# A change to a kernel

A Trainium2 kernel in raw Bass. Each change is traced through the code before it is run; then its result is given, and at the end why.

## The inputs

From the reference program:

~~~python
kernel_name = 'mk_gps_d1_gnn_r8_0a5db4'
~~~

The reference program's inputs, by name, type and shape:

~~~text
x: float32 [1250, 1024]
src: int32 [40000]
dst: int32 [40000]
L0_gnn_W_self0: float32 [1024, 1024]
L0_gnn_W_neigh0: float32 [1024, 1024]
L0_gnn_b0: float32 [1024]
L0_gnn_W_self1: float32 [1024, 1024]
L0_gnn_W_neigh1: float32 [1024, 1024]
L0_gnn_b1: float32 [1024]
L0_mix_Wq: float32 [1024, 1024]
L0_mix_Wk: float32 [1024, 1024]
L0_mix_Wv: float32 [1024, 1024]
L0_mix_proj: float32 [1024, 256]
L0_ffn_Wq: float32 [4, 1024, 1024]
L0_ffn_bq: float32 [4, 1024]
L0_ffn_Wk: float32 [4, 1024, 1024]
L0_ffn_bk: float32 [4, 1024]
L0_ffn_Wv: float32 [4, 1024, 1024]
L0_ffn_bv: float32 [4, 1024]
L0_ffn_Wg1: float32 [1024, 128]
L0_ffn_bg1: float32 [128]
L0_ffn_Wg2: float32 [128, 4]
L0_ffn_bg2: float32 [4]
L0_ffn_Wo: float32 [1024, 1024]
L0_ffn_bo: float32 [1024]
~~~

## The kernel

This version passes the check below. Parts that the changes do not touch are left out, as marked.

~~~python
import concourse.bass as bass
from concourse import mybir
from contextlib import ExitStack
class Count:
    def __init__(self):
        self.n, self.turn, self.per = 0, None, 0
    def add(self):
        self.n += 1
        return self.n if self.turn is None else self.turn * self.per + self.n
    def enter(self, turn, per):
        self.turn, self.per, self.start = turn, per, self.n
    def leave(self, turns):
        assert self.n - self.start == self.per, (self.n - self.start, self.per)
        self.turn, self.n = None, self.start + self.per * turns
def gps_layer_kernel(nc, x, src, dst, W_self0, W_neigh0, b0, W_self1, W_neigh1, b1,
                     mWq, mWk, mWv, proj, fWq, fbq, fWk, fbk, fWv, fbv, Wg1, bg1, Wg2, bg2,
                     Wo, bo, out, adj, base, y0hi, y0lo, s0T, x2d, qhi, qlo, khi, klo, vhi, vlo,
                     degrow):
    f32, f32r = mybir.dt.float32, mybir.dt.float32r
    bf16, f16, i32 = mybir.dt.bfloat16, mybir.dt.float16, mybir.dt.int32
    u32 = mybir.dt.uint32
    ALU, ACT, AX = mybir.AluOpType, mybir.ActivationFunctionType, mybir.AxisListType
    ds = bass.ds
    R, D = x.shape
    T = 125
    NT = R // T
    KB = D // 128
    E = src.shape[0]
    ET = E // T
    GE = 4
    NG = ET // GE
    RING = 4 * GE
    PF_ = proj.shape[1]
    PB = PF_ // 128
    DW = 32
    NW = -(-R // DW)
    AW = NW * DW
    KW = NT * DW
    NE = fWq.shape[0]
    H, HD = 16, 64
    WQ = 256
    NQ = D // WQ
    CH = [(0, 418), (418, 416), (834, 416)]
    CM = CH[0][1]
    HB = 4
    UN = 3 * NT
    LAG = 3
    SCORES_AT = [3 * t for t in range(NT)]
    ROWS_AT = [min(q + 3, UN - 1) for q in SCORES_AT]
    OUT_AT = [(4, 5, 7, 8, 10, 11), (4, 6, 7, 9, 10, 12), (5, 6, 8, 9, 10, 12)]
    OUT_STEPS = [(NT * (k + 1) - 1 + d, k, part) for k in range(3 * HB) for part, d in enumerate(OUT_AT[k % 3])]
    def output_steps(n, first, last):
        steps = [(k, part) for at_, k, part in OUT_STEPS if at_ == n or (last and n == HB * UN and at_ > n)]
        return steps + [(k - 3 * HB, part) for at_, k, part in OUT_STEPS if at_ - HB * UN == n and not first
                        and n < HB * UN]
    MG = [(0, 4), (4, 8), (8, NT)]
    SCH = [(0, 512), (512, 512), (1024, R - 1024)]
    SCALE = 0.125
    FAST_MAX = 4096.0
    assert R == NT * T and E == ET * T and ET == NG * GE and NW % 2 == 0
    ctx = ExitStack()
    with ctx:
        def sb(name, shape, dt=f32):
            return ctx.enter_context(nc.sbuf_tensor(name, shape, dt))
        def sem(name):
            return ctx.enter_context(nc.semaphore(name))
# ... lines 67 to 75 left out
        stat = sb("stat", [T, NT, 3])
        zcol = sb("zcol", [T, 2])
        qkvb = sb("qkvb", [128, 3 * KB])
        pooled = sb("pooled", [128, NT, KB])
# ... lines 80 to 88 left out
        ARENA = 208160
# ... lines 90 to 93 left out
        def at(name, shape, dt, offset):
            return nc.alloc_sbuf_tensor_at(name, shape, dt, offset=base_at + offset)
# ... lines 96 to 103 left out
        o += 32768
        G0 = o
        raw = at("raw", [NG, 2, GE * T], i32, D0)
        iotw = at("iotw", [128, NW], f32, D0 + 4000)
# ... lines 108 to 113 left out
        brow = at("brow", [1, 4, NW], f32, W0 + 22688)
        K0 = G0 + 77088
        slo = at("slo", [T, ET], f32, K0)
        key = at("key", [T, ET], f32, K0 + 1280)
# ... lines 118 to 120 left out
        bint = at("bint", [1, 2, NW], i32, K0 + 3616)
        adjr = at("adjr", [T, NT, AW], f32r, G0)
        ohs = at("ohs", [T, RING, 128], bf16, G0 + 61984)
        ohk = at("ohk", [T, RING, KW], bf16, G0 + 61984 + 256 * RING)
        degp = at("degp", [T, R], f32, D0)
        Mqh = at("Mqh", [128, KB, PF_], f32r, G0)
        Mql = at("Mql", [128, KB, PF_], f32r, G0 + 8192)
        Mkh = at("Mkh", [128, KB, PF_], f32r, G0 + 16384)
        Mkl = at("Mkl", [128, KB, PF_], f32r, G0 + 24576)
        L = G0 + 32768
        prh = at("prh", [128, KB, PF_], f32r, L)
        prl = at("prl", [128, KB, PF_], f32r, L + 8192)
        prf = at("prf", [128, KB, PF_], f32, L + 16384)
        xs = at("xs", [T, 2, D], f32, L + 24576)
        xn = at("xn", [T, 2, D], f32, L + 32768)
        xnh = [at(f"xnh{i}", [T, D], f32r, L + 4096 * i) for i in range(2)]
        xnl = [at(f"xnl{i}", [T, D], f32r, L + 8192 + 4096 * i) for i in range(2)]
        kph = at("kph", [T, 2, PF_], f32r, L + 16384)
        kpl = at("kpl", [T, 2, PF_], f32r, L + 18432)
        qph = at("qph", [128, PB, R], f32r, L)
        qpl = at("qpl", [128, PB, R], f32r, L + 10016)
        elm = at("elm", [128, 2, CM], f32, L + 20480)
        elf = at("elf", [128, 2, CM], f32, L + 40960)
        GTh = at("GTh", [128, KB, PF_], f32r, L + 24576)
        GTl = at("GTl", [128, KB, PF_], f32r, L + 32768)
        kvh = at("kvh", [128, PB, D], f32r, G0 + 16384)
        kvl = at("kvl", [128, PB, D], f32r, G0 + 24576)
        xr = at("xr", [T, 2, D], f32, G0)
        bt2 = at("bt2", [T, 2, 512], f32, G0 + 8192)
        b1B = at("b1B", [T, D], f32, G0 + 12288)
        y0t = [at(f"y0t{c}", [T, 4, WQ], f32, G0 + 51200 + 4096 * c) for c in range(2)]
        s0t = at("s0t", [128, 4, CM], f32, G0 + 51200)
        ot2 = [at(f"ot2{c}", [128, 4, CM], f32, G0 + 16384 + 6720 * c) for c in range(2)]
        y0sh = [at(f"y0sh{i}", [T, NT, 128], f32r, G0 + 51200 + 10240 * i) for i in range(2)]
        y0sl = [at(f"y0sl{i}", [T, NT, 128], f32r, G0 + 56320 + 10240 * i) for i in range(2)]
        s0c = at("s0c", [128, 2, CM], f32, G0 + 71744)
        zt = at("zt", [128, 2, CM], f32, G0 + 75104)
        deginvB = at("deginvB", [128, R], f32, D0)
        y1l = at("y1l", [T, NT, D], f32r, G0)
        bs = at("bs", [T, 4, WQ], f32, D0)
        adt = [at(f"adt{i}", [T, NT, 128], f32r, W0 + 5120 * i) for i in range(2)]
        b2 = at("b2", [T, 2, D], f32, W0 + 10240)
        x2s = at("x2s", [T, 2, D], f32, W0 + 18432)
        x2n = at("x2n", [T, 2, D], f32, W0 + 26624)
        V0 = G0 + 40960
        y1h = at("y1h", [T, NT, D], f32r, V0)
        wg1 = at("wg1", [128, KB, 128], f32, W0 + 34816)
        wg2 = at("wg2", [128, NE], f32, W0 + 38912)
        bgr = at("bgr", [1, 8], f32, W0 + 38944)
        bg1c = at("bg1c", [128, 1], f32, W0 + 38976)
        wst2 = at("wst2", [128, 2, 2, KB // 2, WQ], f32, G0)
        b3 = at("b3", [NE, 3, D], f32, V0)
        place = [[G0 + 5024 * b for b in (6, 7, 0, 1)]] + [[W0 + 5024 * (4 * k + b) for b in range(4)] for k in range(2)]
        place += [[G0 + 5024 * b for b in (2, 3, 4, 5)]]
        KH = [at(f"KH{i}", [128, R], f32r, place[i][0]) for i in range(HB)]
        QS = [at(f"QS{i}", [128, R], f32r, place[i][1]) for i in range(HB)]
        KM = [at(f"KM{i}", [HD + 2, R], f32r, place[i][2]) for i in range(HB)]
        QM = [at(f"QM{i}", [HD + 2, R], f32r, place[i][3]) for i in range(HB)]
        VS = [at(f"VS{i}", [T, NT, 2 * HD], f32r, V0 + 5120 * i) for i in range(2)]
        VL = [at(f"VL{i}", [T, NT, HD], f32r, V0 + 10240 + 2560 * i) for i in range(2)]
        EX = [at(f"EX{i}", [T, CM], f32, V0 + 15360 + 1696 * i) for i in range(3)]
        EH = [at(f"EH{i}", [T, CM], f32r, V0 + 20448 + 1696 * i) for i in range(4)]
        EL = [at(f"EL{i}", [T, CM], f32r, V0 + 27232 + 1696 * i) for i in range(4)]
        RB = at("RB", [HD, CM], f32, V0 + 34016)
        OB = [at(f"OB{i}", [128, CM], f32, V0 + 35712 + 1696 * i) for i in range(2)]
        MB = at("MB", [T, 2, HD + 2], f32r, V0 + 39104)
# ... lines 187 to 189 left out
        ps = ctx.enter_context(nc.psum_tensor("ps", [128, 8 * 512], f32))
        def bank(i, p=128, n=512, c=0):
            return ps[0:p, 512 * i + c:512 * i + c + n]
        names = ["Mq", "Mk", "GT", "QP", "KV", "NUM", "Y0", "S0", "HT", "Y1", "S1", "X2", "Q", "K", "V", "O"]
        tiles = [KB, KB, 4, PB * 3, 4 * PB, 2 * NT, 4 * NT, 3 * KB, 3 * KB, 4 * NT, 4 * NT, 2 * NT, 3 * KB, 3 * KB,
                 4 * NT, 4 * NT]
        split = {"Mq", "Mk", "GT", "KV", "Y0", "Y1", "Q", "K", "V"}
        N, HI, STORED = {}, {}, {}
# ... lines 198 to 207 left out
        ST_END = st
        ORDER = ["Mq", "Mk", "KV", "Y0", "S0", "Y1", "S1", "Q", "K", "V", "O"]
        SIZE = dict(zip(names, tiles))
        def slot_free(ph, u, i):
            k = ORDER.index(ph)
            before = 0 if k == 0 else N[ORDER[k - 1]] + SIZE[ORDER[k - 1]] * (3 + u) // 4
            same = N[ph] + SIZE[ph] * (1 + u) // 4
            if isinstance(i, int):
                return (before, same)[i]
            return i * (same - before) + before
# ... lines 218 to 221 left out
        WRDY = {k: 4 * i for i, k in enumerate(["Mq", "Mk", "Y0", "S0", "Y1", "S1", "Q", "K", "V", "O"])}
# ... lines 223 to 237 left out
        s_done = sem("s_done")
# ... lines 239 to 255 left out
        s_xn = sem("s_xn")
        s_xg = sem("s_xg")
        s_xh = sem("s_xh")
        s_xl = sem("s_xl")
        s_T = sem("s_T")
        s_Thi = sem("s_Thi")
        s_Tlo = sem("s_Tlo")
        s_kp = sem("s_kp")
        s_G = sem("s_G")
        s_elm = sem("s_elm")
        s_ele = sem("s_ele")
        s_elf = sem("s_elf")
        s_elh = sem("s_elh")
        s_ell = sem("s_ell")
        s_wt = sem("s_wt")
        s_wthi = sem("s_wthi")
        s_wtlo = sem("s_wtlo")
        s_z = sem("s_z")
        s_xr = [sem(f"s_xr{k}") for k in range(2)]
        s_bt = [sem(f"s_bt{k}") for k in range(2)]
        s_b1 = sem("s_b1")
        s_y0 = [sem(f"s_y0{k}") for k in range(2)]
        s_s0 = [sem(f"s_s0{k}") for k in range(2)]
        s_zt = sem("s_zt")
        s_hh = sem("s_hh")
        s_bs = [sem(f"s_bs{k}") for k in range(4)]
        s_at = [sem(f"s_at{k}") for k in range(2)]
        s_b2 = [sem(f"s_b2{k}") for k in range(2)]
        s_x2 = [sem(f"s_x2{k}") for k in range(2)]
        s_x2n = sem("s_x2n")
        s_pool = sem("s_pool")
        s_gmm = sem("s_gmm")
        s_ghid = sem("s_ghid")
        s_top = sem("s_top")
        s_gate = sem("s_gate")
        s_we_first = [sem(f"s_we_first{k}") for k in range(2)]
        s_qk = [sem(f"s_qk{k}") for k in range(HB)]
        s_qk_first = sem("s_qk_first")
# ... lines 294 to 310 left out
        block = ctx.enter_context(nc.Block())
        xt = x.rearrange("(t p) c -> t p c", p=T)
        def wait_apart(eng, sem_, value):
            eng.wait_ge(sem_, value)
            if not isinstance(value, int):
                eng.sem_inc(s_passed, 1)
        def load_qk(eng, h):
            k, rows = h % HB, slice(h * HD, (h + 1) * HD)
            for d_, a_ in ((KH[k][0:HD], khi), (KH[k][HD:128], khi), (QS[k][0:HD], qhi), (QS[k][HD:128], qlo),
                           (KM[k][0:HD], klo), (QM[k][0:HD], qhi)):
                eng.dma_start(d_.bitcast(f32), a_[rows, :]).then_inc(s_qk[k] if h else s_qk_first, 16)
        def low_written(i, n, last):
            if n % 3 == 2:
                return s_el[0], i * (HB * UN // 3) + (n // 3 + 1 + 1)
            if last and n // UN == HB - 1:
                q = n % UN
                return s_el[2], 2 * (q // 3) + q % 3 + 1
            return s_el[1], i * (2 * HB * UN // 3) + (2 * (n // 3) + n % 3 + 1 + 2)
        @block.sync
        def _(sp):
            for k in range(4):
                sp.sem_inc(s_st[k], 16)
            sp.dma_start(prf[:, :, :], proj.rearrange("(k p) n -> p k n", p=128)).then_inc(s_proj, 16)
            with nc.allow_non_contiguous_dma(reason="one small column layout"):
                sp.dma_start(b0c[:, :], b0.rearrange("(k p) -> p k", p=128)).then_inc(s_small, 16)
            for t in range(2 * NT):
                if t >= 2:
                    sp.wait_ge(s_xn if t < NT + 2 else s_xg, t - 1 if t < NT + 2 else t - 1 - NT)
                sp.dma_start(xs[:, t % 2, :], xt[t % NT, :, :]).then_inc(s_x[t % 2], 16)
                if t == 1:
                    sp.dma_start(raw[:, 0, :], src.rearrange("(p e) -> p e", p=NG)).then_inc(s_edges, 16)
                    sp.dma_start(raw[:, 1, :], dst.rearrange("(p e) -> p e", p=NG)).then_inc(s_edges, 16)
            sp.wait_ge(s_acc, N["KV"])
            sp.dma_start(b1B[:, :], b1.partition_broadcast(T)).then_inc(s_b1, 16)
            for t in range(NT + 1):
                if t < NT:
                    if t >= 2:
                        sp.wait_ge(s_done, 4 + N["NUM"] + 2 * (t - 1))
                    sp.dma_start(xr[:, t % 2, :], xt[t, :, :]).then_inc(s_xr[t % 2], 16)
                if t >= 1:
                    for c in range(2):
                        sp.wait_ge(s_done, 4 + N["NUM"] + 2 * (t - 1) + c + 1)
                        sp.dma_start(base[(t - 1) * T:t * T, 512 * c:512 * c + 512], bt2[:, c, :])\
                          .then_inc(s_bt[c], 16)
            def store_cols(ph, outs, tb):
                with sp.Fori(0, 2) as i:
                    for j in range(12):
                        u, b, c = j // 6, j // 3 % 2, j % 3
                        c0, cn = CH[c]
                        slot = (N[ph] + j) % 4
                        sp.wait_ge(s_done, i * 12 + (4 + N[ph] + j + 1))
                        for o_, t_ in zip(outs, tb):
                            dst_ = o_[ds(i * 512 + (2 * u + b) * 128, 128), c0:c0 + cn]
                            sp.dma_start(dst_, t_[:, slot, 0:cn]).then_inc(s_st[slot], 16)
            def store_rows(ph, outs, tb):
                with sp.Fori(0, 2) as i:
                    for j in range(2 * NT):
                        u, t = j // NT, j % NT
                        slot = (N[ph] + j) % 4
                        sp.wait_ge(s_done, i * (2 * NT) + (4 + N[ph] + j + 1))
                        for o_, t_ in zip(outs, tb):
                            sp.dma_start(o_[t * T:(t + 1) * T, ds(i * 512 + u * WQ, WQ)], t_[0:T, slot, 0:WQ])\
                              .then_inc(s_st[slot], 16)
            def stored(ph_next):
                for k in range(4):
                    sp.wait_ge(s_st[k], STORED[ph_next])
# ... lines 377 to 380 left out
            def load_y0(blk):
                for a_, d_ in zip(y0v, (y0sh, y0sl)):
                    sp.dma_start(d_[blk % 2][:, :, :].bitcast(f32), a_[:, :, blk * 128:(blk + 1) * 128])\
                      .then_inc(s_y0[blk % 2], 16)
# ... lines 385 to 387 left out
            for blk in range(KB):
                for c, (c0, cn) in enumerate(CH):
# ... lines 390 to 401 left out
                    if m == 5:
# ... lines 403 to 405 left out
                        with nc.allow_non_contiguous_dma(reason="one small column layout"):
                            sp.dma_start(deginv[:, :], degrow.rearrange("(t p) -> p t", p=T)).then_inc(s_row, 16)
            store_rows("S1", [base], [bs])
            stored("X2")
            sp.wait_ge(s_acc, N["X2"])
            sp.wait_ge(s_adj, 16 * NT)
            adv = adj.rearrange("(b p) d -> p b d", p=T)
            for t in range(NT + 1):
                if t < NT:
# ... lines 415 to 418 left out
                    if t >= 2:
                        sp.wait_ge(s_done, 4 + N["X2"] + 2 * (t - 1))
                    sp.dma_start(b2[:, t % 2, :], base[t * T:(t + 1) * T, :]).then_inc(s_b2[t % 2], 16)
                if t >= 1:
                    sp.wait_ge(s_done, 4 + N["X2"] + 2 * t)
# ... lines 424 to 437 left out
            def load_v(h):
                k, cols = h % 2, slice(h * HD, (h + 1) * HD)
                for d_, a_ in ((VS[k][:, :, 0:HD], vhi), (VL[k][:, :, :], vlo)):
                    sp.dma_start(d_.bitcast(f32), a_.rearrange("(s p) c -> p s c", p=T)[:, :, cols])\
                      .then_inc(s_v[k], 16)
# ... lines 443 to 462 left out
        def _(g):
            def mix_load(q, kh):
                wv = (mWq, mWk)[q // 4].rearrange("(k p) n -> p k n", p=128)
                g.dma_start(Wst[:, kh, :, :], wv[:, 4 * kh:4 * kh + 4, q % 4 * WQ:(q % 4 + 1) * WQ]).then_inc(s_w[kh], 16)
# ... lines 467 to 473 left out
            g.affine_select(out=ident[:, :], in_=ident[:, :], compare_op=ALU.not_equal, fill=1.0,
                            base=0, pattern=[[-1, 128]], channel_multiplier=1).then_inc(s_const, 1)
            imp = dict(allow_small_or_imprecise_dtypes=True)
            g.iota(iot[:, :], pattern=[[1, KW]], base=0, channel_multiplier=0, **imp).then_inc(s_const, 1)
            g.iota(tk[:, :], pattern=[[KW, NW]], base=0, channel_multiplier=0, **imp).then_inc(s_const, 1)
            g.iota(iotw[:, :], pattern=[[1, NW]], base=0, channel_multiplier=0, **imp).then_inc(s_const, 1)
            g.iota(iot4[:, :], pattern=[[1, NE]], base=0, channel_multiplier=0, **imp).then_inc(s_const, 1)
            g.iota(pcol[:, 0:1], pattern=[[0, 1]], base=NG, channel_multiplier=-1, **imp).then_inc(s_const, 1)
            g.iota(pcol[:, 1:2], pattern=[[0, 1]], base=1, channel_multiplier=1, **imp).then_inc(s_const, 1)
            gp = [1]
            def split_half(w, u, kh, hi_value):
                g.tensor_copy(Wh[u][:, 4 * kh:4 * kh + 4, :], w).then_inc(s_gp, 1)
                g.wait_ge(s_gp, hi_value)
                g.tensor_sub(Wl[u][:, 4 * kh:4 * kh + 4, :], w, Wh[u][:, 4 * kh:4 * kh + 4, :].bitcast(f32))\
                 .then_inc(s_wready, 1)
            def cols_(i, u):
                c0 = i * 512 + u * WQ
                return slice(c0, c0 + WQ) if isinstance(i, int) else ds(c0, WQ)
# ... lines 492 to 533 left out
            def expert_load(q, kh):
                wv = (fWq, fWk, fWv)[q // 4].rearrange("e (k p) n -> p e k n", p=128)
                for a, e in enumerate((e1, e2)):
                    g.dma_start(wst2[:, kh, a, :, :], wv[:, ds(e, 1), 4 * kh:4 * kh + 4, q % 4 * WQ:(q % 4 + 1) * WQ]
                                .rearrange("p e k n -> p (e k) n")).then_inc(s_we[kh], 16)
# ... lines 539 to 565 left out
            def exp_lows(i, hh):
                for q in range(UN):
                    n = hh * UN + q
                    if q % 3 < 2:
                        cn = CH[q // NT][1]
                        wait_apart(g, s_ex, i * (HB * UN) + (n + 1 + 2))
                        g.tensor_sub(EL[n % 4][:, 0:cn], EX[n % 3][:, 0:cn], EH[n % 4][:, 0:cn].bitcast(f32))\
                         .then_inc(s_el[1], 1)
# ... lines 574 to 581 left out
        def _(act):
# ... lines 583 to 597 left out
            def window_out(w, u):
                wait_apart(act, s_win, w + 1)
                act.copy(adjr[:, :, ds(w * DW, DW)].bitcast(f32),
                         bank(4 + u, T, KW).rearrange("p (b d) -> p b d", d=DW)).then_inc(s_winev, 1)
            def transposed_hi(t, m):
                for b in range(2):
                    act.wait_ge(s_T, m(b))
                    act.copy(XTh[:, 4 * b:4 * b + 4, t], bank(4 + b, 128, 4 * T).rearrange("p (k n) -> p k n", n=T))\
                       .then_inc(s_Thi, 1)
            def feature_exp(m, p, n_):
                act.wait_ge(s_elm, m + 1)
                act.activation(elm[0:p, m % 2, 0:n_], elm[0:p, m % 2, 0:n_], ACT.Exp).then_inc(s_ele, 1)
            def weights_hi(q):
                for kh in range(2):
                    act.wait_ge(s_w[kh], 16 * (q + 1))
                    if kh == 0 and q >= 2:
                        act.wait_ge(s_acc, 2 * (q - 1))
                    act.copy(Wh[q % 2][:, 4 * kh:4 * kh + 4, :], Wst[:, kh, :, :]).then_inc(s_whi, 1)
# ... lines 616 to 639 left out
            for j in range(4):
                act.copy(GTh[:, 2 * j:2 * j + 2, :].rearrange("p a n -> p (a n)"), bank(j)).then_inc(s_hi, 1)
            for j in range(PB * 3):
                c0, cn = CH[j % 3]
                feature_exp(NT + j, 128, cn)
                act.wait_ge(s_elf, NT + j + 1)
                act.copy(qph[:, j // 3, c0:c0 + cn], elf[:, (NT + j) % 2, 0:cn]).then_inc(s_elh, 1)
            for j in range(4):
                for b in range(4):
                    act.wait_ge(s_wt, 4 * j + b + 1)
                    if b == 0:
                        act.wait_ge(s_acc, slot_free("KV", j % 2, j // 2))
                    act.copy(Wh[j % 2][:, 2 * b:2 * b + 2, :].rearrange("p a n -> p (a n)"), bank(4 + b))\
                       .then_inc(s_wthi, 1)
                for b in range(PB):
                    m = PB * j + b
                    act.wait_ge(s_acc, N["KV"] + m + 1)
                    act.copy(kvh[:, b, j * WQ:(j + 1) * WQ], bank((N["KV"] + m) % 4, 128, WQ)).then_inc(s_hi, 1)
            for k in range(2):
                act.wait_ge(s_bt[k], 16 * NT)
            def y0_windows(i, j):
                if j in WIN_Y0:
                    k = WIN_Y0.index(j)
                    window_out(act.snap(i * len(WIN_Y0) + k), k % 2)
            highs("Y0", 2, 2 * NT, lambda i, j: y0t[0][0:T, (N["Y0"] + j) % 4, 0:WQ], p=T, cols=lambda j: WQ, uses=32,
                  after=y0_windows)
            act.wait_ge(s_done, 4 + N["S0"])
            for k in range(4):
                act.wait_ge(s_st[k], STORED["S0"])
            with act.Fori(0, 2) as i:
                for j in range(12):
                    slot, cn = (N["S0"] + j) % 4, CH[j % 3][1]
                    wait_apart(act, s_acc, i * 12 + (N["S0"] + j + 1))
                    wait_apart(act, s_st[slot], i * 48 + (STORED["S0"] + 16 * (j // 4)))
                    act.copy(s0t[:, slot, 0:cn], bank(slot, 128, cn)).then_inc(s_done, 1)
                    for k in WIN_S0[j]:
                        window_out(act.snap(i * NS0 + (2 * len(WIN_Y0) + k)), k % 2)
            for m in range(3 * KB):
# ... lines 678 to 683 left out
            with act.Fori(0, 2) as i:
                for j in range(2 * NT):
                    slot, u, t = (N["S1"] + j) % 4, j // NT, j % NT
                    act.wait_ge(s_st[slot], i * 80 + (STORED["S1"] + 16 * (j // 4)))
                    act.dma_start(bs[:, slot, :], base[t * T:(t + 1) * T, ds(i * 512 + u * WQ, WQ)])\
                       .then_inc(s_bs[slot], 16)
            for t in range(NT):
# ... lines 691 to 712 left out
            def maxima_rows(i, h1, grp):
                t0, t1 = MG[grp]
                act.wait_ge(s_mt, i * (HB * NT) + (h1 * NT + t1))
                act.copy(QM[h1 % HB][HD:HD + 2, t0 * T:t1 * T], ps[HD:HD + 2, 3584:3584 + (t1 - t0) * T])\
                   .then_inc(s_mr, 1)
            def output_hi(i, k):
                h, (c0, cn) = k // 3, CH[k % 3]
                rows = slice(HD * (h % 2), HD * (h % 2) + HD)
                blk = i * (HB // 2) + h // 2
                act.wait_ge(s_ob, i * (3 * HB) + (k + 1 + 2))
                act.activation(XTh[rows, ds(blk, 1), c0:c0 + cn].rearrange("p a n -> p (a n)"), OB[k % 2][rows, 0:cn],
                               ACT.Identity, bias=qkvb[rows, ds(blk + 2 * KB, 1)]).then_inc(s_ao, 1)
# ... lines 725 to 758 left out
        def _(dve):
# ... lines 760 to 764 left out
            def tick(ins):
                ins.then_inc(s_dve, 1)
                return own.add()
            def order(ins):
                dve.wait_ge(s_dve, tick(ins))
            def flat(a):
                return a.rearrange("p a n -> p (a n)")
# ... lines 772 to 780 left out
            def window_onehots(w):
                lo = dve.value_load(bint[0:1, 0, ds(w, 1)], min_val=0, max_val=NG - 1)
                cnt = dve.value_load(bint[0:1, 1, ds(w, 1)], min_val=1, max_val=NG)
                before = dve.snap(tot, min_val=0, max_val=NW * NG)
                dve.reg_mov(at_tile, lo * GE)
                tk_ = tk[0:T, ds(w, 1)]
                with dve.Fori(0, cnt) as k:
                    col = dve.snap(at_tile, min_val=0, max_val=ET - GE)
                    r = dve.snap(((before + k) & (RING // GE - 1)) * GE, min_val=0, max_val=RING - GE)
                    dve.wait_ge(s_ohfree, (before + k) + 1)
                    ohs_, ohk_ = ohs[:, ds(r, GE), :], ohk[:, ds(r, GE), :]
                    slo_, key_ = slo[:, ds(col, GE)], key[:, ds(col, GE)]
                    v_.tensor_tensor(ohs_, iot[0:T, 0:128].unsqueeze(1).to_broadcast([T, GE, 128]),
                                     slo_.unsqueeze(2).to_broadcast([T, GE, 128]), ALU.is_equal)
                    for m in range(GE):
                        ins = v_.tensor_scalar(ohk_[:, m, :], iot[0:T, :], tk_, key_[:, m:m + 1], ALU.add, ALU.is_equal)
                    ins.then_inc(s_oh, 1)
                    dve.reg_add(at_tile, at_tile, GE)
                dve.reg_add(tot, tot, cnt)
# ... lines 800 to 817 left out
            def normalise(t, src_, dst_, done):
# ... lines 819 to 825 left out
                order(v_.tensor_copy(mv[:, 1:2], mv[:, 0:1].bitcast(i32)))
                order(v_.tensor_scalar(mv[:, 2:3].bitcast(i32), mv[:, 1:2], -1.0, float(0x5F3759DF), ALU.mult, ALU.add))
                est = mv[:, 2:3]
                for step in range(3):
                    order(v_.tensor_scalar(mv[:, 3:4], est, est, var, ALU.mult, ALU.mult))
                    order(v_.tensor_scalar(mv[:, 4:5], mv[:, 3:4], -0.5, 1.5, ALU.mult, ALU.add))
                    new = rstd if step == 2 else mv[:, 5 + step:6 + step]
                    order(v_.tensor_mul(new, est, mv[:, 4:5]))
                    est = new
                v_.tensor_scalar(dst_, src_, mean, rstd, ALU.subtract, ALU.mult).then_inc(done, 1)
            def transposed_lo(t, m, sums=None, parts=(True, True)):
                for b in range(2):
                    a = bank(4 + b, 128, 4 * T).rearrange("p (k n) -> p k n", n=T)
                    if parts[0]:
                        dve.wait_ge(s_Thi, m(b))
                    if sums is not None and parts[0]:
                        tick(v_.tensor_reduce(pooled[:, sums, 4 * b:4 * b + 4], a, AX.X, ALU.add))
                    if parts[1]:
                        v_.tensor_sub(XTl[:, 4 * b:4 * b + 4, t], a, XTh[:, 4 * b:4 * b + 4, t].bitcast(f32))\
                          .then_inc(s_Tlo, 1)
            def feature(m, a, p, n_, full, hi_, lo_):
                s = m % 2
                dve.wait_ge(*full)
                v_.tensor_scalar(elm[0:p, s, 0:n_], a, 0.0, None, ALU.min).then_inc(s_elm, 1)
                dve.wait_ge(s_ele, m + 1)
                ins = v_.scalar_tensor_tensor(elf[0:p, s, 0:n_], a, 0.0, elm[0:p, s, 0:n_], ALU.max, ALU.add)
                ins.then_inc(s_elf, 1)
                dve.wait_ge(s_elh, m + 1)
                v_.tensor_sub(lo_, elf[0:p, s, 0:n_], hi_.bitcast(f32)).then_inc(s_ell, 1)
            def x_tile(t):
                dve.wait_ge(s_x[t % 2], 16 * (t // 2 + 1))
                if t >= 2:
                    dve.wait_ge(s_T, 2 * (t - 1))
                normalise(t, xs[:, t % 2, :], xn[:, t % 2, :], s_xn)
# ... lines 860 to 871 left out
            def edges(t):
# ... lines 873 to 879 left out
                elif t < NT - 1:
                    order(v_.scalar_tensor_tensor(bf_, sf, float(T * (t + 1)), bf_, ALU.is_ge, ALU.add))
                elif t == NT - 1:
                    v_.scalar_tensor_tensor(slf, bf_, -float(T), sf, ALU.mult, ALU.add).then_inc(s_idx, 1)
                    order(v_.scalar_tensor_tensor(kf, bf_, float(DW), df, ALU.mult, ALU.add))
                    v_.scalar_tensor_tensor(kf, hf, float(KW - DW), kf, ALU.mult, ALU.add).then_inc(s_idx, 1)
                else:
                    order(v_.tensor_reduce(gmm[:, 0:1], hf, AX.X, ALU.min))
                    order(v_.tensor_reduce(gmm[:, 1:2], hf, AX.X, ALU.max))
                    order(v_.tensor_scalar(cond[:, 0, :], iotw[0:NG, :], gmm[:, 0:1], None, ALU.is_ge))
                    order(v_.scalar_tensor_tensor(cond[:, 0, :], iotw[0:NG, :], gmm[:, 1:2], cond[:, 0, :],
                                                  ALU.is_le, ALU.mult))
                    for a in range(2):
                        v_.tensor_scalar(cond[:, 1 + a, :], cond[:, 0, :], pcol[0:NG, a:a + 1], None, ALU.mult)\
                          .then_inc(s_idx, 1)
            def edge_bounds():
                dve.wait_ge(s_idxT, 1)
                tick(v_.tensor_copy(slo[:, :].rearrange("e (p g) -> e g p", g=GE),
                                    bank(4, T, ET).rearrange("e (g p) -> e g p", g=GE)))
                dve.wait_ge(s_idxT, 2)
                tick(v_.tensor_copy(key[:, :].rearrange("e (p g) -> e g p", g=GE),
                                    bank(5, T, ET).rearrange("e (g p) -> e g p", g=GE)))
                dve.wait_ge(s_idxT, 3)
                for a in range(2):
                    v_.tensor_reduce(bnd[:, a:a + 1], bank(6, NW, NG, a * NG), AX.X, ALU.max).then_inc(s_idx, 1)
            def window_bounds():
                dve.wait_ge(s_idxT, 4)
                order(v_.tensor_scalar(brow[:, 0, :], bank(7, 1, NW), -1.0, float(NG), ALU.mult, ALU.add))
                order(v_.tensor_sub(brow[:, 1, :], bank(7, 1, NW, NW), brow[:, 0, :]))
                order(v_.tensor_scalar(brow[:, 2, :], brow[:, 0, :], float(NG - 1), None, ALU.min))
                order(v_.tensor_scalar(brow[:, 3, :], brow[:, 1, :], 1.0, None, ALU.max))
                v_.tensor_copy(bint[:, :, :], brow[:, 2:4, :]).then_inc(s_bnd, 1)
            for t in range(NT + 1):
                if t < NT:
# ... lines 914 to 918 left out
                    v_.tensor_scalar(xn[:, t % 2, :], xs[:, t % 2, :], stat[:, t, 0:1], stat[:, t, 2:3],
                                     ALU.subtract, ALU.mult).then_inc(s_xg, 1)
                if t >= 1:
                    m = t - 1
# ... lines 923 to 932 left out
                dve.wait_ge(s_elf, NT + j + 1)
                dve.sem_inc(s_done, 1)
                if j == 1:
                    edge_bounds()
                if j == 3:
                    window_bounds()
            for j in range(4):
                for b in range(4):
                    dve.wait_ge(s_wthi, 4 * j + b + 1)
                    v_.tensor_sub(flat(Wl[j % 2][:, 2 * b:2 * b + 2, :]), bank(4 + b),
                                  flat(Wh[j % 2][:, 2 * b:2 * b + 2, :]).bitcast(f32)).then_inc(s_wtlo, 1)
                for b in range(PB):
                    m = PB * j + b
                    dve.wait_ge(s_hi, HI["KV"] + m + 1)
                    v_.tensor_sub(kvl[:, b, j * WQ:(j + 1) * WQ], bank((N["KV"] + m) % 4, 128, WQ),
                                  kvh[:, b, j * WQ:(j + 1) * WQ].bitcast(f32)).then_inc(s_done, 1)
            dve.wait_ge(s_b1, 16)
            for t in range(NT):
                dve.wait_ge(s_xr[t % 2], 16 * (t // 2 + 1))
                order(v_.tensor_add(xr[:, t % 2, :], xr[:, t % 2, :], b1B[:, :]))
                dve.wait_ge(s_z, t + 1)
                order(v_.tensor_scalar(zcol[:, 0:1], bank(4 + t % 2, T, 1), 1e-8, None, ALU.add))
                order(v_.reciprocal(zcol[:, 1:2], zcol[:, 0:1]))
                for c in range(2):
                    m = N["NUM"] + 2 * t + c
                    dve.wait_ge(s_acc, m + 1)
                    if t:
                        dve.wait_ge(s_bt[c], 16 * t)
                    v_.scalar_tensor_tensor(bt2[:, c, :], bank(m % 4, T, 512), zcol[:, 1:2],
                                            xr[:, t % 2, 512 * c:512 * c + 512], ALU.mult, ALU.add).then_inc(s_done, 1)
            def y0_windows(i, j):
                if j + 2 in WIN_Y0:
                    window_onehots(dve.snap(i * len(WIN_Y0) + WIN_Y0.index(j + 2)))
            lows("Y0", 2, 2 * NT, lambda i, j: y0t[0][0:T, (N["Y0"] + j) % 4, 0:WQ],
                 lambda i, j: y0t[1][0:T, (N["Y0"] + j) % 4, 0:WQ].bitcast(f32r), p=T, cols=lambda j: WQ,
                 before=y0_windows)
            def column_sums(c0, n_):
                v_.tensor_reduce(degp[:, ds(c0, n_)], adjr[:, :, ds(c0, n_)].bitcast(f32).rearrange("p b d -> p d b"),
                                 AX.X, ALU.add).then_inc(s_degp, 1)
            dve.wait_ge(s_winev, 2 + 2 * len(WIN_Y0) - 1)
            column_sums(0, DW * (2 * len(WIN_Y0) - 1))
            with dve.Fori(0, 2) as i:
                for k in range(NS0):
                    w = dve.snap(i * NS0 + (2 * len(WIN_Y0) + k))
                    window_onehots(w)
                    dve.wait_ge(s_winev, i * NS0 + (2 + 2 * len(WIN_Y0) + k))
                    column_sums(dve.snap(i * (NS0 * DW) + (2 * len(WIN_Y0) + k - 1) * DW), DW)
            dve.wait_ge(s_winev, 2 + NW)
            column_sums((NW - 1) * DW, R - (NW - 1) * DW)
            for c, (c0, cn) in enumerate(CH):
                dve.wait_ge(s_deg, c + 1)
                v_.tensor_scalar(deginvB[:, c0:c0 + cn], bank((6, 7, 4)[c], 128, cn), 1.0, None, ALU.max)\
                  .then_inc(s_dve, 1)
                last = own.add()
            dve.wait_ge(s_dve, last)
            order(v_.tensor_reduce(degmax[:, 0:1], deginvB[0:1, :], AX.X, ALU.max))
# ... lines 989 to 992 left out
            for m in range(3 * KB):
# ... lines 994 to 1000 left out
                order(v_.tensor_add(z, z, s0c[:, m % 2, 0:cn]))
                v_.tensor_scalar(z, z, b0c[:, m // 3:m // 3 + 1], 0.0, ALU.add, ALU.max).then_inc(s_zt, 1)
                dve.wait_ge(s_hh, m + 1)
                v_.tensor_sub(XTl[:, m // 3, c0:c0 + cn], z, XTh[:, m // 3, c0:c0 + cn].bitcast(f32)).then_inc(s_done, 1)
# ... lines 1005 to 1013 left out
            for t in range(NT + 1):
                if t < NT:
# ... lines 1016 to 1020 left out
                    for c in range(2):
                        m = N["X2"] + 2 * t + c
                        dve.wait_ge(s_acc, m + 1)
                        v_.scalar_tensor_tensor(x2s[:, s, 512 * c:512 * c + 512], bank(m % 4, T, 512), deginv[:, t:t + 1],
                                                b2[:, s, 512 * c:512 * c + 512], ALU.mult, ALU.add).then_inc(s_done, 1)
                    dve.wait_ge(s_done, 4 + N["X2"] + 2 * t + 2)
                    normalise(t, x2s[:, s, :], x2n[:, s, :], s_x2n)
# ... lines 1028 to 1030 left out
            def combine(q4, kh, q):
                sa, sb_ = wst2[:, kh, 0, :, :], wst2[:, kh, 1, :, :]
                if isinstance(q4, int) and q4 + q == 0:
                    dve.wait_ge(s_we_first[kh], 32)
                else:
                    dve.wait_ge(s_we[kh], q4 * 32 + 32 * q)
                order(v_.tensor_scalar(sa, sa, wsel[:, 0:1], None, ALU.mult))
                v_.scalar_tensor_tensor(sa, sb_, wsel[:, 1:2], sa, ALU.mult, ALU.add).then_inc(s_comb, 1)
            dve.wait_ge(s_dve, own.n)
            order(v_.tensor_reduce(pool8[:, :], pooled[:, :, :].rearrange("p t k -> p k t"), AX.X, ALU.add))
            v_.tensor_scalar(pool8[:, :], pool8[:, :], 1.0 / R, None, ALU.mult).then_inc(s_pool, 1)
            transposed_lo(slice((NT - 1) * T, R), None, parts=(False, True))
            order(v_.memset(gate[:, :], -3.0e38))
# ... lines 1044 to 1051 left out
            dve.wait_ge(s_ghid, 2)
            order(v_.tensor_scalar(gate[:, 34:35], gate[:, 33:34], 1.0, None, ALU.add))
            order(v_.reciprocal(gate[:, 40:41], gate[:, 34:35]))
            order(v_.tensor_mul(gate[:, 41:42], gate[:, 33:34], gate[:, 40:41]))
            for e in range(2):
                order(v_.tensor_scalar(gate[:, 44 + 4 * e:48 + 4 * e], iot4[:, :], gidxf[:, e:e + 1],
                                       gate[:, 40 + e:41 + e], ALU.is_equal, ALU.mult))
            v_.tensor_add(gate[:, 52:56], gate[:, 44:48], gate[:, 48:52]).then_inc(s_pool, 1)
            dve.wait_ge(s_gmm, 3)
# ... lines 1061 to 1072 left out
                def next_quarter(i, j):
                    if j % 6 in (1, 2):
                        combine(i * 2, j % 6 - 1, 4 * a + j // 6 + 1)
# ... lines 1076 to 1088 left out
            def maxima(i, m, first_bank=0):
                n = i * (HB * NT) + m
                dve.wait_ge(s_s, n + 1)
                v_.tensor_reduce(att_m[:, m % 2:m % 2 + 1], ps[0:T, 512 * first_bank:512 * first_bank + R], AX.X, ALU.max)\
                  .then_inc(s_mx, 1)
                dve.wait_ge(s_mx, n + 1)
                if m >= 2:
                    dve.wait_ge(s_mt, n - 1)
                order(v_.tensor_scalar(MB[:, m % 2, HD:HD + 1], att_m[:, m % 2:m % 2 + 1], -1.0, None, ALU.mult))
                v_.scalar_tensor_tensor(MB[:, m % 2, HD + 1:HD + 2], att_m[:, m % 2:m % 2 + 1], -1.0,
                                        MB[:, m % 2, HD:HD + 1].bitcast(f32), ALU.mult, ALU.subtract).then_inc(s_mb, 1)
            def output(i, k, part):
                h, cn = k // 3, CH[k % 3][1]
                rows = slice(HD * (h % 2), HD * (h % 2) + HD)
                if part == 0:
                    dve.wait_ge(s_pv, i * (HB * UN) + (NT * (k + 1) + 4))
                if part < 3:
                    a, b = cn * part // 3, cn * (part + 1) // 3
                    order(v_.reciprocal(RB[:, a:b], ps[HD:128, 2560 + 512 * (k % 2) + a:2560 + 512 * (k % 2) + b]))
                    return
                v_.tensor_mul(OB[k % 2][rows, 0:cn], bank(5 + k % 2, HD, cn), RB[:, 0:cn]).then_inc(s_ob, 1)
            def output_lo(i, k):
                h, (c0, cn) = k // 3, CH[k % 3]
                rows = slice(HD * (h % 2), HD * (h % 2) + HD)
                blk = i * (HB // 2) + h // 2
                dve.wait_ge(s_ao, i * (3 * HB) + (k + 1))
                v_.scalar_tensor_tensor(XTl[rows, ds(blk, 1), c0:c0 + cn].rearrange("p a n -> p (a n)"),
                                        OB[k % 2][rows, 0:cn], qkvb[rows, ds(blk + 2 * KB, 1)],
                                        XTh[rows, ds(blk, 1), c0:c0 + cn].rearrange("p a n -> p (a n)").bitcast(f32),
                                        ALU.add, ALU.subtract).then_inc(s_aol, 1)
            def outputs(i, n, first, last):
                for k, part in output_steps(n, first, last):
                    if part < 4:
                        output(i, k, part)
                    elif part == 5:
                        output_lo(i, k)
# ... lines 1125 to 1159 left out
        def _(pe):
# ... lines 1161 to 1164 left out
            def three(dst_, ah, al, bh, bl, start, stop):
                mm(dst_, ah, bh, start=start, stop=False)
                mm(dst_, ah, bl, start=False, stop=False)
                return mm(dst_, al, bh, start=False, stop=stop)
            def wait_weights(i, ph, u):
                pe.wait_ge(s_wready, i * 4 + (2 * (WRDY[ph] + u + 1) + 2))
# ... lines 1171 to 1222 left out
            def transposes(src_, sem_):
                for b in range(2):
                    for k in range(4):
                        c0 = (4 * b + k) * 128
                        ins = tr(bank(4 + b, 128, T, k * T), src_[:, c0:c0 + 128], ident[0:T, 0:T])
                    ins.then_inc(sem_, 1)
# ... lines 1229 to 1320 left out
            pe.wait_ge(s_ell, NT + PB * 3)
            pe.wait_ge(s_done, 4 + N["NUM"])
            for t in range(NT):
                rows = slice(t * T, (t + 1) * T)
                if t >= 2:
                    pe.wait_ge(s_done, 4 + N["NUM"] + 2 * (t - 2) + 1)
                for b in range(PB):
                    mm(bank(4 + t % 2, T, 2), qph[:, b, rows], onesr[:, :], start=b == 0, stop=False)
# ... lines 1329 to 1338 left out
            def y0_windows(i, j):
                if j in WIN_Y0:
                    k = WIN_Y0.index(j)
                    window(pe.snap(i * len(WIN_Y0) + k), k % 2)
            weights_moving("Y0", XTh, XTl, T, NT, after=y0_windows)
            def s0_windows(i, j):
                for k in WIN_S0[j]:
                    window(pe.snap(i * NS0 + (2 * len(WIN_Y0) + k)), k % 2)
# ... lines 1347 to 1353 left out
            def counts_product(dst_, ys, a, exact_first):
                n_s = len(ys)
                for s_i in range(n_s):
                    yh, yl, ad = ys[s_i]
                    for part, y_ in enumerate((yh, yl)):
                        y_, ad_ = (y_, ad) if exact_first else (y_.bitcast(f32), ad.bitcast(f32))
                        l_, r_ = (y_, ad_) if a else (ad_, y_)
                        ins = mm(dst_, l_, r_, start=s_i == 0 and part == 0, stop=s_i == n_s - 1 and part == 1)
                return ins
            def aggregate_cols(fast):
                for blk in range(KB):
                    for c, (c0, cn) in enumerate(CH):
                        m = 3 * blk + c
                        if c == 0:
                            pe.wait_ge(s_y0[blk % 2], 32 * (blk // 2 + 1))
                        pe.wait_ge(s_done, N["HT"] + m + 1)
                        ins = counts_product(bank((N["HT"] + m) % 4, 128, cn),
                                             [(y0sh[blk % 2][:, s, :], y0sl[blk % 2][:, s, :], adjr[:, s, c0:c0 + cn])
                                              for s in range(NT)], True, fast)
                        ins.then_inc(s_acc, 1)
# ... lines 1374 to 1437 left out
            def maxima_row(i, m):
                t = m % NT
                grp = [t in range(a, b) for a, b in MG].index(True)
                pe.wait_ge(s_mb, i * (HB * NT) + (m + 1))
                if t == MG[grp][0] and m:
                    pe.wait_ge(s_mr, i * (3 * HB) + (m // NT * 3 + grp))
                tr(bank(7, HD + 2, T, (t - MG[grp][0]) * T), MB[:, m % 2, :].bitcast(f32), ident[0:T, 0:T])\
                    .then_inc(s_mt, 1)
            def key_scores(i, n):
                k, q = n // UN, n % UN
                (c0, cn), j = CH[q // NT], q % NT
                keys = slice(j * T, (j + 1) * T)
                if q == 0:
                    pe.wait_ge(s_mr, i * (3 * HB) + 3 * (k + 1))
                pe.wait_ge(s_ex, i * (HB * UN) + (n + 1))
                mm(bank(3 + n % 2, T, cn), KH[k][:, keys], QS[k][:, c0:c0 + cn], start=True, stop=False)
                mm(bank(3 + n % 2, T, cn), KM[k][:, keys], QM[k][:, c0:c0 + cn], start=False, stop=True)\
                    .then_inc(s_sc, 1)
# ... lines 1456 to 1470 left out
            def heads(i, first, last):
                for n in range(HB * UN + (LAG if last else 0)):
                    h, q = n // UN, n % UN
                    ahead = not (last and h == HB - 1) and n < HB * UN
                    if q in SCORES_AT and ahead:
                        query_scores(i, (h + 1) * NT + SCORES_AT.index(q))
                    if n < HB * UN:
                        key_scores(i, n)
                    if n >= LAG or not first:
                        values(i, n - LAG, last)
                    if q in ROWS_AT and ahead:
                        maxima_row(i, (h + 1) * NT + ROWS_AT.index(q))
# ... lines 1483 to 1493 left out
            def chunks_written(t):
                pe.wait_ge(s_aol, 3 * (H - 1) + [(t + 1) * T <= c0 + cn for c0, cn in CH].index(True) + 1)
            weights_moving("O", XTh, XTl, T, NT, before=chunks_written)
_INS = ['x', 'src', 'dst', 'L0_gnn_W_self0', 'L0_gnn_W_neigh0', 'L0_gnn_b0', 'L0_gnn_W_self1', 'L0_gnn_W_neigh1',
# ... lines 1498 to 1500 left out
_OUTS = [((1250, 1024), 'float32')]
_SCRATCH = [("adj", (1250, 1280)), ("base", (1250, 1024)), ("y0hi", (1250, 1024)), ("y0lo", (1250, 1024)),
# ... lines 1503 to 1505 left out
def kernel(**inputs):
# ... lines 1507 to 1512 left out
    for name in _INS:
        a = _np.ascontiguousarray(inputs[name])
        arrays[f"in_{name}_dram"] = a
        args.append(nc.dram_tensor(f"in_{name}_dram", a.shape, _mybir.dt.from_np(a.dtype), kind="ExternalInput").ap())
    for i, (shape, dtype) in enumerate(_OUTS):
        dt = _mybir.dt.from_np(_np.dtype(dtype))
        args.append(nc.dram_tensor(f"out_{i}_dram", shape, dt, kind="ExternalOutput").ap())
    for name, shape in _SCRATCH:
        args.append(nc.dram_tensor(f"scratch_{name}", shape, _mybir.dt.float32, kind="Internal").ap())
# ... lines 1522 to 1526 left out
~~~

## The check

Each version is built for the chip and then run in the instruction-level simulator with its race detector on. The run must end, and the outputs must be finite and agree with the reference within bounds. A version can fail by a data race, a semaphore race, a deadlock, NaN or inf, wrong values, a read of memory that it has not written, or a refusal by the build. The simulator fills memory that was never written with NaN and refuses most reads of bytes that still belong to an earlier tile.

## Change 1, to the kernel above

~~~diff
--- before.py
+++ after.py
@@ -145,8 +145,8 @@
         GTl = at("GTl", [128, KB, PF_], f32r, L + 32768)
         kvh = at("kvh", [128, PB, D], f32r, G0 + 16384)
         kvl = at("kvl", [128, PB, D], f32r, G0 + 24576)
-        xr = at("xr", [T, 2, D], f32, G0)
-        bt2 = at("bt2", [T, 2, 512], f32, G0 + 8192)
+        xr = at("xr", [T, 3, D], f32, G0)
+        bt2 = at("bt2", [T, 4, 512], f32, G0 + 53248)
         b1B = at("b1B", [T, D], f32, G0 + 12288)
         y0t = [at(f"y0t{c}", [T, 4, WQ], f32, G0 + 51200 + 4096 * c) for c in range(2)]
         s0t = at("s0t", [128, 4, CM], f32, G0 + 51200)
@@ -271,8 +271,8 @@
         s_wthi = sem("s_wthi")
         s_wtlo = sem("s_wtlo")
         s_z = sem("s_z")
-        s_xr = [sem(f"s_xr{k}") for k in range(2)]
-        s_bt = [sem(f"s_bt{k}") for k in range(2)]
+        s_xr = [sem(f"s_xr{k}") for k in range(3)]
+        s_bt = [sem(f"s_bt{k}") for k in range(4)]
         s_b1 = sem("s_b1")
         s_y0 = [sem(f"s_y0{k}") for k in range(2)]
         s_s0 = [sem(f"s_s0{k}") for k in range(2)]
@@ -344,14 +344,14 @@
             sp.dma_start(b1B[:, :], b1.partition_broadcast(T)).then_inc(s_b1, 16)
             for t in range(NT + 1):
                 if t < NT:
-                    if t >= 2:
-                        sp.wait_ge(s_done, 4 + N["NUM"] + 2 * (t - 1))
-                    sp.dma_start(xr[:, t % 2, :], xt[t, :, :]).then_inc(s_xr[t % 2], 16)
+                    if t >= 3:
+                        sp.wait_ge(s_done, 4 + N["NUM"] + 2 * (t - 2))
+                    sp.dma_start(xr[:, t % 3, :], xt[t, :, :]).then_inc(s_xr[t % 3], 16)
                 if t >= 1:
                     for c in range(2):
                         sp.wait_ge(s_done, 4 + N["NUM"] + 2 * (t - 1) + c + 1)
-                        sp.dma_start(base[(t - 1) * T:t * T, 512 * c:512 * c + 512], bt2[:, c, :])\
-                          .then_inc(s_bt[c], 16)
+                        sp.dma_start(base[(t - 1) * T:t * T, 512 * c:512 * c + 512], bt2[:, (t - 1) % 2 * 2 + c, :])\
+                          .then_inc(s_bt[(t - 1) % 2 * 2 + c], 16)
             def store_cols(ph, outs, tb):
                 with sp.Fori(0, 2) as i:
                     for j in range(12):
@@ -655,8 +655,8 @@
                     m = PB * j + b
                     act.wait_ge(s_acc, N["KV"] + m + 1)
                     act.copy(kvh[:, b, j * WQ:(j + 1) * WQ], bank((N["KV"] + m) % 4, 128, WQ)).then_inc(s_hi, 1)
-            for k in range(2):
-                act.wait_ge(s_bt[k], 16 * NT)
+            for k in range(4):
+                act.wait_ge(s_bt[k], 16 * (NT // 2))
             def y0_windows(i, j):
                 if j in WIN_Y0:
                     k = WIN_Y0.index(j)
@@ -948,18 +948,18 @@
                                   kvh[:, b, j * WQ:(j + 1) * WQ].bitcast(f32)).then_inc(s_done, 1)
             dve.wait_ge(s_b1, 16)
             for t in range(NT):
-                dve.wait_ge(s_xr[t % 2], 16 * (t // 2 + 1))
-                order(v_.tensor_add(xr[:, t % 2, :], xr[:, t % 2, :], b1B[:, :]))
+                dve.wait_ge(s_xr[t % 3], 16 * (t // 3 + 1))
+                order(v_.tensor_add(xr[:, t % 3, :], xr[:, t % 3, :], b1B[:, :]))
                 dve.wait_ge(s_z, t + 1)
                 order(v_.tensor_scalar(zcol[:, 0:1], bank(4 + t % 2, T, 1), 1e-8, None, ALU.add))
                 order(v_.reciprocal(zcol[:, 1:2], zcol[:, 0:1]))
                 for c in range(2):
                     m = N["NUM"] + 2 * t + c
                     dve.wait_ge(s_acc, m + 1)
-                    if t:
-                        dve.wait_ge(s_bt[c], 16 * t)
-                    v_.scalar_tensor_tensor(bt2[:, c, :], bank(m % 4, T, 512), zcol[:, 1:2],
-                                            xr[:, t % 2, 512 * c:512 * c + 512], ALU.mult, ALU.add).then_inc(s_done, 1)
+                    if t >= 2:
+                        dve.wait_ge(s_bt[t % 2 * 2 + c], 16 * (t // 2))
+                    v_.scalar_tensor_tensor(bt2[:, t % 2 * 2 + c, :], bank(m % 4, T, 512), zcol[:, 1:2],
+                                            xr[:, t % 3, 512 * c:512 * c + 512], ALU.mult, ALU.add).then_inc(s_done, 1)
             def y0_windows(i, j):
                 if j + 2 in WIN_Y0:
                     window_onehots(dve.snap(i * len(WIN_Y0) + WIN_Y0.index(j + 2)))
~~~

### Trace

1. The hunks, in order.
   - `xr` grows from 2 to 3 slots at G0. `bt2` grows from 2 to 4 slots and moves from G0+8192 to G0+53248.
   - `s_xr` becomes 3 semaphores and `s_bt` becomes 4.
   - The sync queue loads into `t % 3`, with a wait from t = 3. It stores from slot `(t-1)%2*2+c` and increments the `s_bt` of that same index.
   - The scalar engine waits for four `s_bt` at `16 * (NT // 2)`.
   - The vector engine uses `t % 3` for `xr` and `t % 2 * 2 + c` for `bt2`, and waits for `s_bt` from t = 2 with `16 * (t // 2)`.

2. Sizes. `Mqh` occupies 8192 bytes with KB = 8, so PF_ = 256 and PB = 2. R = 1250, T = 125, NT = 10, D = 1024. `xr` is 3·4096 = 12288 bytes, G0 to G0+12288. `b1B` starts exactly at G0+12288 and ends at G0+16384, where `kvh` starts. `bt2` is 4·2048 = 8192 bytes, G0+53248 to G0+61440. The arena does not grow, because `y0sl[1]` and `zt` already lie above.

3. What is alive under the new `bt2`? L = G0+32768, so `bt2` is L+20480 to L+28672. `qpl` starts at L+10016 and holds 10000 bytes, ending at L+20016, so the query features that the NUM products still read lie 464 bytes below. `elm` (L+20480 to L+23824) and the first half of `GTh` (L+24576 to L+32768) do overlap. `elf` begins at L+40960, `kvh` and `kvl` end at G0+32768, and `ohs` starts at G0+61984, so none of those three touches it.

4. Can `elm` still be in use? Its last users are the feature loop for QP: the vector `min`, the scalar `Exp`, and the vector `scalar_tensor_tensor`. After them the vector engine executes `dve.wait_ge(s_elf, NT + j + 1)`, so its read has completed before the KV part. The `Exp` was awaited earlier through `s_ele`. Nothing is left in flight.

5. Can `GTh` still be read when `bt2` is first written? Its consumer is the KV product. The first write to `bt2` follows `dve.wait_ge(s_acc, m + 1)` with m = N["NUM"]. The Trainium skill's page on TensorE states that matmuls start and end in program order, so the first NUM increment implies every KV matmul has finished. `xs` also starts at L+24576, but `GTh` was written over it well before. The omitted NUM lines are not printed; the printed one reads `qph` and `onesr`.

6. What was under the third `xr` slot, G0+8192 to G0+12288? It is the first half of `Mql`. The old `bt2` came there only after a NUM product, whereas now a DMA arrives there. The sync queue first executes `sp.wait_ge(s_acc, N["KV"])`, which counts every product through QP, the last reader of `Mq`. The `b1B` load lands in the other half of `Mql` behind the same wait. In addition, the load for t = 2 comes in program order after the stores of tile 0, whose waits need `s_done` at 4+N["NUM"]+2. The slot is free on both counts.

7. The `xr` ring by hand.
   - t = 0, 1, 2 go to slots 0, 1, 2 on separate semaphores, and the vector engine waits 16 on each.
   - t = 3 goes to slot 0 after `s_done` ≥ base+2, where base means 4+N["NUM"]. Tile 0 gives exactly two increments, the second after all its reads of slot 0. The vector wait is 16·(3//3+1) = 32.
   - t = 5 goes to slot 2 after base+6, covering tiles 0 to 2; the wait is 32.
   - t = 9 goes to slot 0 after base+14, covering tiles 0 to 6, so its previous user, tile 6, is done; the wait is 64, four loads of slot 0.
   
   Each later increment of one `s_xr` is issued only after the vector engine passed the earlier wait on it, since `s_done` follows that wait. Two loads on one semaphore are therefore never in flight together, which is the hazard the Trainium skill's DMA page warns about.

8. The `bt2` ring by hand.
   - Tile 0 writes slots 0 and 1; tile 1 writes 2 and 3, with no wait and no prior contents to protect.
   - Tile 2 writes slot 0 after `s_bt[0]` ≥ 16, which is tile 0's store. Tile 3 writes slot 2 after `s_bt[2]` ≥ 16, tile 1's store.
   - Tile 5 requires 32 on slots 2 and 3, from tiles 1 and 3. Tile 9 requires 64, from tiles 1, 3, 5 and 7.
   
   The sync side at loop index t stores tile t−1: index 1 gives slots 0 and 1, index 2 gives 2 and 3, index 10 gives tile 9 in 2 and 3. Producer and consumer agree on slot and semaphore. Tile t's store increments its semaphore only after tile t's `s_done`, behind the vector wait of that tile, so no wait can be met by the wrong increment.

9. Do the waits form a cycle? At index t the sync queue waits for base+2(t−2) before the load, already implied by the base+2(t−1) that the stores of index t−1 waited for. Tile t−1 on the vector engine needs load t−1, issued one index earlier, and stores of tile t−3, issued at index t−2. Everything needed is already on the queue.

10. Reuse afterwards. `y0t` spans G0+51200 to G0+59392 and now overlaps `bt2`. It is written by the scalar engine in Y0, and before that come the four waits at 16·5 = 80. Each slot carries five tiles, so 80 is the exact total and means every store has landed. `y0t[1]`, which spans G0+55296 to G0+59392, is written by the vector engine in `lows`; that helper is partly left out, but a low part subtracts the scalar engine's high part, which comes after those waits. `adjr` over `xr` and `b1B` is filled by `window_out` in the same scalar stream after the waits. The one-hot writes of the vector engine start at G0+61984, 544 bytes past `bt2`.

11. Same-engine hazards on the vector engine. The in-place add on `xr` is under `order(...)`, so `scalar_tensor_tensor` reads settled data. `zcol` is rewritten only after the next tile's add under `order(...)`, whose wait covers the earlier readers, and its two producers are both ordered; this is untouched. PSUM banks `m % 4` and `4 + t % 2` keep their guards on `s_done`, whose counts do not change.

12. Legality. All new operands are f32 in SBUF, start at partition 0, and keep contiguous rows. The three extra semaphores count against the 256 on the core, of which some are reserved; the full number is not printable from the shown lines, but the printed ones are below.

13. Weighing. No fault was found. The riskiest new access is the first write of `bt2` over `GTh`, closed by `dve.wait_ge(s_acc, m + 1)`. Next is `y0t` over the last stores, closed by the four waits at 80. The forecast is that the version passes.

Verdict before the run: it passes the check (chance of passing: 93 in 100).

### Result

The version passed the check.

## Why change 1 passed

A near version failed with a data race:

~~~text
RaceCondition: Single-core race (core 0)
READ(GTl_95) without proper synchronization with prior op WRITE(xr_98) that updates s_xr1 to 16, but this READ only waited on s_xr1 >= 0. The prior op is SDMA packets on HWDGE queue of SP (qSPDynamicHW) engines 0,1,2,3,4 (#26 on engine 0).
Prior Instruction I-217 :  SP DMACopy out=[dt.float32@xr_98_set+1024:[[3072, 125], [1, 1024]]] in=[dt.float32@in_x_dram_set+128000:[[1024, 125], [1, 1024]]] queue=qSPDynamicHW mode=Copy oob_is_err=True cce_op=AluOpType.bypass single_packet=False ant_dge_precooked=True  update:S[s_xr1]+=16
[cut]
~~~

From that version to this one:

~~~diff
--- before.py
+++ after.py
@@ -146,6 +146,6 @@
         kvh = at("kvh", [128, PB, D], f32r, G0 + 16384)
         kvl = at("kvl", [128, PB, D], f32r, G0 + 24576)
-        xr = at("xr", [T, 3, D], f32, G0 + 59392)
-        bt2 = at("bt2", [T, 4, 512], f32, G0)
+        xr = at("xr", [T, 3, D], f32, G0)
+        bt2 = at("bt2", [T, 4, 512], f32, G0 + 53248)
         b1B = at("b1B", [T, D], f32, G0 + 12288)
         y0t = [at(f"y0t{c}", [T, 4, WQ], f32, G0 + 51200 + 4096 * c) for c in range(2)]
~~~

The move could most easily have broken where a DMA load lands on a buffer that an earlier phase still reads. The sync queue's only gate for the first `xr` loads is `sp.wait_ge(s_acc, N["KV"])`. Going by the order of `names`, that covers the phases before KV but not KV's own products.

The near version put `xr` at G0+59392, so slot 1 was G0+63488 to G0+67584. `GTl` is at L+32768, which is G0+65536 to G0+73728. The message names exactly this pair: the DMA of x at element 128000 (tile 1) into `xr` at element 1024 (slot 1), and a read of `GTl` that waited only on `s_xr1 >= 0`. The reader's own instruction is cut; a KV-phase product is likely.

Here `xr` lies at G0 to G0+12288, over `Mqh` and the first half of `Mql`, whose consumers come before KV, so the same gate suffices.

`bt2` now covers the first half of `GTh`, but the vector engine writes it only after `dve.wait_ge(s_acc, m + 1)` with m at least `N["NUM"]`, later than every KV product. The rule, that a wait must cover the last reader of the bytes, comes from the code and the message. In-order matmul completion comes from the Trainium skill's page on TensorE.

The trace in hindsight. The forecast was right. Steps 5 and 6 decided it: `bt2` waits for a NUM product, while `xr` needs only `N["KV"]`. Step 3 is false in one range: "the first half of `GTh` (L+24576 to L+32768)". That range is all 8192 bytes of `GTh`; its first half, the part `bt2` covers, ends at L+28672. The conclusion stands. The ring counts recount correctly: 64 for the last load of slot 0, and 80 for each `s_bt`. Steps 5, 6 and 10 rested partly on left-out lines: the tensor engine's product loops, the computation of `N`, and `lows`. The pass settles those doubts for the simulator only; a chip run is not run.

To carry over. When a DMA-filled buffer is moved onto bytes of an earlier phase, compare its byte range, slot by slot, with each buffer there, and check that the wait before the first load counts past that buffer's last reader. A compute-written buffer with a later wait may be safe where the DMA's target is not.
